# A change to a kernel

A Trainium2 kernel in raw Bass. Each change is traced through the code before it is run; then its result is given, and at the end why.

## The inputs

The reference program's inputs, by name, type and shape:

~~~text
x: float32 [2, 512, 144]
cond_1152: float32 [2, 144]
L0_cond_W_qkv: float32 [144, 432]
L0_cond_b_qkv: float32 [432]
L0_cond_W_proj: float32 [144, 144]
L0_cond_b_proj: float32 [144]
L0_cond_W_fc1: float32 [144, 576]
L0_cond_b_fc1: float32 [576]
L0_cond_W_fc2: float32 [576, 144]
L0_cond_b_fc2: float32 [144]
L0_cond_W_ada: float32 [144, 864]
L0_cond_b_ada: float32 [864]
L1_cond_qkv_w: float32 [144, 432]
L1_cond_qkv_b: float32 [432]
L1_cond_proj_w: float32 [144, 144]
L1_cond_proj_b: float32 [144]
L1_cond_fc1_w: float32 [144, 576]
L1_cond_fc1_b: float32 [576]
L1_cond_fc2_w: float32 [576, 144]
L1_cond_fc2_b: float32 [144]
L1_cond_ada_w: float32 [144, 864]
L1_cond_ada_b: float32 [864]
L2_cond_P: float32 [144, 64]
L2_cond_W: float32 [2016, 144]
L2_cond_b: float32 [2016]
L3_cond_w_adaln: float32 [144, 864]
L3_cond_b_adaln: float32 [864]
L3_cond_w_qkv: float32 [144, 432]
L3_cond_b_qkv: float32 [432]
L3_cond_w_proj: float32 [144, 144]
L3_cond_b_proj: float32 [144]
L3_cond_w_gate: float32 [144, 4]
L3_cond_w1: float32 [4, 144, 576]
L3_cond_b1: float32 [4, 576]
L3_cond_w2: float32 [4, 576, 144]
L3_cond_b2: float32 [4, 144]
~~~

## The kernel

This version passes the check below. Parts that the changes do not touch are left out, as marked.

~~~python
from contextlib import ExitStack
import concourse.bass as bass
from concourse import mybir
from concourse.alu_op_type import AluOpType as ALU
F32 = mybir.dt.float32
F32R = mybir.dt.float32r
ACT = mybir.ActivationFunctionType
AX = mybir.AxisListType
RED = bass.bass_isa.ReduceOp
B, L, C = 2, 512, 144
T = B * L // 128
H, D = 16, 9
FF = 4 * C
E = 4
NL = 3
TAIL = C - 128
ROT = 64
GR = 4
NG = H // GR
EPS = 1e-6
MC = [(0, 128), (128, 128), (256, 128), (384, 128), (512, 64)]
QC, KC, VC, PC, W1C = 0, 512, 1024, 1184, 1328
COLS = [W1C + FF, W1C + FF, W1C + E * FF + E]
GC = W1C + E * FF
NSQ = 16
TAYLOR = 12
EXPM_BANK = 5
MASKS_ON_ACT = 3
SCORES_AFTER = 6
UNITS = 4 * B * NG
def unit_of(v):
    return divmod(v, 4) if 0 <= v < UNITS else None
ROW_PERIOD, ROW_AT, DOTS_AT, UPDATE_AT = 6, 2, 3, 5
ROWS_IN_ATTENTION = (8 * 16 - UPDATE_AT - 1) // ROW_PERIOD + 1
ROWS_IN_MLP = 6
HEADS_ROW = ROT - 2 * T - ROWS_IN_MLP
HEADS_END = HEADS_ROW + 2 * T
FIRST_ROWS = HEADS_ROW - ROWS_IN_ATTENTION - ROWS_IN_MLP
def row_steps(n, m, at=ROW_AT):
    step, off = divmod(m - at, ROW_PERIOD)
    return [FIRST_ROWS + step] if n == 0 and off == 0 and 0 <= step < ROWS_IN_ATTENTION else []
def mlp_step(n, b, m):
    first = [HEADS_ROW - ROWS_IN_MLP, HEADS_END, None][n]
    place = {(0, 2): 0, (0, 4): 1, (1, 2): 2, (1, 4): 3, (2, 0): 4, (2, 1): 5}.get((b, m))
    return [] if first is None or place is None else [first + place]
def expm_steps(j):
    each = -(-(TAYLOR + NSQ) // (T + 1))
    return range(each * j, min(each * (j + 1), TAYLOR + NSQ))
def build(nc, t, out):
    with ExitStack() as ctx:
        def sb(name, shape, dt=F32):
            return ctx.enter_context(nc.sbuf_tensor(name, shape, dt))
        def sem(name):
            return ctx.enter_context(nc.semaphore(name))
        psum = ctx.enter_context(nc.psum_tensor("psum", [128, 8, 512], F32))
# ... lines 56 to 70 left out
        Pb = ws[:, 4096:8192].rearrange("p (n s q) -> p n s q", n=4, s=2)
        mt = sb("mt", [128, 2, 512])
        nmx = sb("nmx", [128, 2, 16])
        mhi = sb("mhi", [128, 2, 16], F32R)
        oT = sb("oT", [128, 2, 512])
        tBf = oT[:].rearrange("p s q -> p (s q)")
        rden = sb("rden", [128, 16])
        G = sb("G", [128, B, 5, 512])
        Gf = G[:].rearrange("p b m q -> p (b m q)")
        adaA = [Gf[:, 2368 * s:2368 * s + 1184] for s in range(2)]
        adaB = [Gf[0:17, 2368 * s + 1184:2368 * s + 2368] for s in range(2)]
        skA, skB = ws[:, 0:4096], ws[0:17, 4096:8192]
        hq = Gf[:, 0:T * 3 * C].rearrange("p (t c) -> p t c", t=T)
        prod = [ws[:, k * H * H * D:(k + 1) * H * H * D] for k in range(3)]
        hden = ws[:, 6912:6912 + T * H].rearrange("p (t h) -> p t h", t=T)
        hmax = ws[:, 7040:7040 + 2 * H].rearrange("p (t h) -> p t h", t=2)
        tmp = sb("tmp", [128, 4, 2 * C])
        acc = tmp[:].rearrange("p n c -> p (n c)").rearrange("p (t c) -> p t c", c=C)
        WA = sb("WA", [128, COLS[2]])
        WB = sb("WB", [96, COLS[2]], F32R)
        W2 = sb("W2", [128, E, 5, C])
        WAs = [WA, sb("WA1", [128, COLS[1]]), WA]
        WBs = [WB, sb("WB1", [96, COLS[1]], F32R), WB]
        W2s = [W2, sb("W21", [128, 1, 5, C]), W2]
        spare = W2[:, 1:E].rearrange("p e m c -> p (e m c)")
        raws = [spare, spare, ws[:, 4096:8192]]
        cA = sb("cA", [128, 4, B])
        cB = sb("cB", [17, 4, B])
        srepA = sb("srepA", [128, B, 128])
        srepB = sb("srepB", [17, B, 128])
        mod = sb("mod", [128, NL, 4, 2, B])
        gates = sb("gates", [128, NL, B, 2 * C])
        stats = sb("stats", [128, T, 6])
        mv = sb("mv", [128, T, 2])
        rstd = sb("rstd", [128, T])
        vare = sb("vare", [128, T])
        power = sb("power", [128, T + 1])
        sgn = sb("sgn", [ROT, ROT])
        thr = sb("thr", [128, NSQ])
        eye2 = sb("eye2", [128, 2 * ROT])
        skew = sb("skew", [128, ROT])
        skp = sb("skp", [128, 2, ROT])
        n1 = sb("n1", [128, 2])
        sq = sb("sq", [128, 3, NSQ])
        Rm = sb("Rm", [128, 2, ROT])
        Rk = sb("Rk", [128, 2, ROT])
        QA = sb("QA", [128, 2, C])
        vrow = sb("vrow", [128, C])
        vsq = sb("vsq", [128, C])
        qs = sb("qs", [128, 8])
        junk = sb("junk", [128, 2, C])
        tiny = sb("tiny", [128, 1])
        dots = sb("dots", [128, 2])
        ucol = sb("ucol", [128, 2])
        UTx = sb("UTx", [128, 224])
        RU = sb("RU", [128, C])
        MA = sb("MA", [128, B, C])
        MB = sb("MB", [96, B, C], F32R)
        hS = tBf.rearrange("p (n h k) -> p n h k", n=4, h=H)
        hO = tmp[:].rearrange("p n c -> p (n c)").rearrange("p (t c) -> p t c", c=C)
        Rm_flat = Rm[:].rearrange("p s n -> p (s n)")
        Rk_flat = Rk[:].rearrange("p s n -> p (s n)")
        MBf = tmp[0:96, 0, :].rearrange("p (b c) -> p b c", b=B)
        lg = sb("lg", [128, T, E])
        m1 = sb("m1", [128, T])
        ahead, tied = (mt[:, k, 0:T * E * E].rearrange("p (t e f) -> p t e f", t=T, e=E) for k in range(2))
        cnt = sb("cnt", [128, 2, T, E])
        cw = sb("cw", [128, T, E])
        den = sb("den", [128, T])
        filled = [sem(f"bank{k}_filled") for k in range(8)]
        drained = [sem(f"bank{k}_drained") for k in range(8)]
        const_in = sem("const_in")
        ada_in = [sem(f"ada{n}_in") for n in range(NL)]
        wa_in = [sem(f"weights{n}_in") for n in range(NL)]
        raw_in = [sem(f"tail_weights{n}_in") for n in range(NL)]
        wb_high = sem("wb_high")
        skew_in = sem("skew_in")
        x_in = sem("x_in")
        sgn_in = sem("sgn_in")
        basis_in = sem("basis_in")
        preset = sem("preset")
        silu_exp = sem("silu_exp")
        silu_done = sem("silu_done")
        wb_done = sem("wb_done")
        xe_nat = sem("xe_nat")
        xe_dup = sem("xe_dup")
        tB_done = sem("tB_done")
        hi_done = sem("hi_done")
        km_act = sem("km_act")
        km_pool = sem("km_pool")
        mt_done = sem("mt_done")
        x_done = sem("x_done")
        x_final = sem("x_final")
        norm_max = sem("norm_max")
        rm_init = sem("rm_init")
        rm_less_one = sem("rm_less_one")
        rowsum = sem("rowsum")
        vrow_ready = sem("vrow_ready")
        dots_done = sem("dots_done")
        reflector_done = sem("reflector_done")
        basis_updated = sem("basis_updated")
        var_done = sem("var_done")
        rstd_done = sem("rstd_done")
        kept_done = sem("kept_done")
        ut_done = sem("ut_done")
        m_done = sem("m_done")
        lg_exp = sem("lg_exp")
        hprod_done = sem("hprod_done")
        hsum_done = sem("hsum_done")
        hs_done = sem("hs_done")
        hp_done = sem("hp_done")
        ho_done = sem("ho_done")
        head_norm = sem("head_norm")
        lg_ready = sem("lg_ready")
        stored = sem("stored")
        dve_step = sem("dve_step")
        pool_step = sem("pool_step")
        ada_h = [t[f"ada{n}"] for n in range(NL)]
        block = ctx.enter_context(nc.Block())
        use = {}
        uses = [0] * 8
        def full(eng, job):
            k, n = use[job]
            eng.wait_ge(filled[k], n)
            return psum[:, k, :]
        def empty(job):
            return drained[use[job][0]]
        def evacuated(eng, job):
            k, n = use[job]
            eng.wait_ge(drained[k], n)
        def by_quarters(ap, s):
            return ap.rearrange("p (v u a) -> p a u v", v=4, u=4) if s == 3 else ap
        def in_order(ap, s):
            return ap.rearrange("p (a u v) -> p a u v", u=4, v=4) if s == 3 else ap
        @block.tensor
        def _(pe):
            def claim(job, k):
                if uses[k]:
                    pe.wait_ge(drained[k], uses[k])
                uses[k] += 1
                use[job] = (k, uses[k])
                return psum[:, k, :]
            def tail_mm(o, lhsT, rhs, stop=True):
                return pe.matmul(o, lhsT, rhs, start=False, stop=stop)
            def ada_vectors(n, part):
                if part == 0:
                    pe.wait_ge(ada_in[n], 32)
                    claim(("ada", n), 6)
                o = psum[:, 6, :]
                for kind in (2 * part, 2 * part + 1):
                    for ab, (c0, m) in enumerate(((0, 128), (128, 96))):
                        at = (kind * 2 + ab) * B
                        c = kind * 224 + c0
                        pe.matmul(o[0:m, at:at + B], adaA[n % 2][:, c:c + m], cA[:, 3, :], start=True, stop=False)
                        last = tail_mm(o[0:m, at:at + B], adaB[n % 2][:, c:c + m], cB[:, 3, :])
                if part == 1:
                    last.then_inc(filled[6], 1)
            def gate_vectors(n):
                for b in range(B):
                    k = 6 - 2 * b
                    o = claim(("gate", n, b), k)
                    pe.matmul(o[:, 0:2 * C], srepA[:, b, :], adaA[n % 2][:, 896:1184], start=True, stop=False)
                    tail_mm(o[:, 0:2 * C], srepB[:, b, :], adaB[n % 2][:, 896:1184]).then_inc(filled[k], 1)
            def generators(part):
                if part == 0:
                    pe.wait_ge(skew_in, 32)
                    claim("skew", 5)
                o = psum[:, 5, :]
                for j in range(ROT // 8 * part, ROT // 8 * (part + 1)):
                    pe.matmul(o[0:ROT, 2 * j:2 * j + 2], skA[:, j * ROT:(j + 1) * ROT], cA[:, 3, :], start=True, stop=False)
                    last = tail_mm(o[0:ROT, 2 * j:2 * j + 2], skB[:, j * ROT:(j + 1) * ROT], cB[:, 3, :])
                if part == 7:
                    last.then_inc(filled[5], 1)
            def exponential(k):
                if k == 0:
                    pe.wait_ge(rm_init, 1)
                o = claim(("expm", k), EXPM_BANK)
                if k:
                    evacuated(pe, ("expm", k - 1))
                for b in range(B):
                    rows = slice(64 * b, 64 * b + 64)
                    for s in range(2):
                        left = skp[rows, s, :] if k < TAYLOR else Rm[rows, 1 - s, :]
                        last = pe.matmul(o[rows, s * ROT:(s + 1) * ROT], left, Rm[rows, s, :], start=True, stop=True)
                last.then_inc(filled[EXPM_BANK], 1)
            def reflect_row(i):
                if i:
                    pe.wait_ge(basis_updated, i)
                o = claim(("house", i), 7)
                pe.matmul(o[:, 0:C - i], ident[0:ROT, i:i + 1].broadcast_to([ROT, 128]), QA[0:ROT, 0, i:C],
                          start=True, stop=True).then_inc(filled[7], 1)
            def subspace_map():
                pe.wait_ge(basis_updated, ROT)
                o = claim("UT", 6)
                pe.transpose(o[0:ROT, 0:64], QA[64:128, 0, 0:ROT], ident[64:128, 64:128])
                pe.transpose(o[0:ROT, 64:C], QA[0:80, 1, 0:ROT], ident[0:80, 0:80]).then_inc(filled[6], 1)
                pe.wait_ge(ut_done, 1)
                pe.wait_ge(rm_less_one, 1)
                o = claim("RU", 6)
                for b in range(B):
                    rows = slice(64 * b, 64 * b + 64)
                    last = pe.matmul(o[rows, 0:C], Rm[rows, 1, :], UTx[rows, 0:C], start=True, stop=True)
                last.then_inc(filled[6], 1)
                evacuated(pe, "RU")
                for b in range(B):
                    o = claim(("MA", b), 6)
                    rows = slice(64 * b, 64 * b + 64)
                    pe.matmul(o[:, 0:C], UTx[rows, 0:128], RU[rows, :], start=True, stop=True)
                    pe.matmul(o[0:96, C:2 * C], UTx[rows, 128:224], RU[rows, :], start=True, stop=True).then_inc(filled[6], 1)
            pe.wait_ge(const_in, 16 * 7)
            pe.wait_ge(silu_done, 1)
            def to_features(s):
                for half in range(2):
                    pe.wait_ge(xe_dup, 2 * (2 * s + half + 1))
                    o = claim(("tA", s, half), 2 * half)
                    for j in range(4):
                        last = pe.transpose(o[:, j * 128:(j + 1) * 128], xe[:, 4 * half + j, 0:128], ident[:])
                    last.then_inc(filled[2 * half], 1)
                    o = claim(("tB", s, half), 2 * half + 1)
                    for j in range(4):
                        last = pe.transpose(o[0:96, j * 128:(j + 1) * 128], xe[:, 4 * half + j, 128:224], ident[:])
                    last.then_inc(filled[2 * half + 1], 1)
            for i in range(FIRST_ROWS):
                if i == 0:
                    pe.wait_ge(basis_in, 16)
                    pe.wait_ge(const_in, 16 * 7)
                reflect_row(i)
                if i == 0:
                    pe.wait_ge(silu_done, 1)
                if i < 2:
                    ada_vectors(0, i)
                if i == 2:
                    gate_vectors(0)
                if i == 3:
                    to_features(0)
                if 3 <= i < 11:
                    generators(i - 3)
                for n in (1, 2):
                    if i == 9 + 2 * n:
                        ada_vectors(n, 0)
                        ada_vectors(n, 1)
                    if i == 10 + 2 * n:
                        gate_vectors(n)
            def ready(s, half):
                evacuated(pe, ("tA", s, half))
                pe.wait_ge(tB_done, 2 * s + half + 1)
            def token_major(name, s, wa, wb, width, banks):
                for pair in range(T // 2):
                    if pair % 2 == 0:
                        ready(s, pair // 2)
                    k = banks[pair % len(banks)]
                    o = claim((*name, pair), k)
                    for j in range(2):
                        tok = slice((2 * pair + j) * 128, (2 * pair + j + 1) * 128)
                        pe.matmul(o[:, j * width:(j + 1) * width], tA[:, tok], wa(pair // 2), start=True, stop=False)
                        last = tail_mm(o[:, j * width:(j + 1) * width], tB[:, tok], wb(pair // 2))
                    last.then_inc(filled[k], 1)
            def st_mm(n, i, kb, half):
                if kb == 0 and half == 0:
                    evacuated(pe, ("mt", n, i))
                claim(("st", n, i, kb, half), 2 * half)
                for s in range(2):
                    last = pe.matmul(psum[:, 2 * half + s, :], km[:, i % 3, 2 * s + half, kb * 128:(kb + 1) * 128],
                                     q2[:, i % 2, :], start=True, stop=True)
                last.then_inc(filled[2 * half], 1)
            def pv_mm(n, i, kb):
                if kb == 0:
                    claim(("pv", n, i), 6)
                unit = ((n // 2 * 8 + i) * 4 + kb) * 2
                for pr in range(2):
                    evacuated(pe, ("st", n, i, kb, pr))
                for c in range(GR):
                    pr, s = c % 2, c // 2
                    last = pe.matmul(psum[32 * c:32 * c + 32, 6, :], Vh[:, (i // NG) * 4 + kb, (i % NG) * GR + c, :],
                                     Pb[:, (unit + pr) % 4, s, :], start=(kb == 0), stop=(kb == 3))
                if kb == 3:
                    last.then_inc(filled[6], 1)
            def mx_mm(n, i, qt, j):
                for c in ((0, 2, 1, 3)[j],):
                    k = 4 + j % 2
                    o = claim(("mx", n, i, qt, c), k)
                    pe.matmul(o, q1[:, i % 2, qt * 128:(qt + 1) * 128], km[:, i % 3, c, :],
                              start=True, stop=True).then_inc(filled[k], 1)
                    for step in row_steps(n, (i * 4 + qt) * 4 + j):
                        reflect_row(step)
            def mt_mm(n, i):
                pe.wait_ge(mt_done, 2 * (n // 2 * 8 + i + 1))
                o = claim(("mt", n, i), 7)
                for qt in range(4):
                    last = pe.transpose(o[:, qt * 128:(qt + 1) * 128], mt[:, i % 2, qt * 128:(qt + 1) * 128], ident[:])
                last.then_inc(filled[7], 1)
            def ot_mm(n, i):
                evacuated(pe, ("pv", n, i))
                o = claim(("ot", n, i), 7)
                for qt in range(4):
                    last = pe.transpose(o[:, qt * 128:(qt + 1) * 128], oT[:, i % 2, qt * 128:(qt + 1) * 128], ident[:])
                last.then_inc(filled[7], 1)
            def hidden(n, e, b, s):
                ready(s, b)
                for m, (c0, w) in enumerate(MC):
                    k = m % 4
                    o = claim(("f1", n, e, b, m), k)
                    c = W1C + e * FF + c0
                    pe.matmul(o[0:w, :], WAs[n][:, c:c + w], tA[:, b * L:(b + 1) * L], start=True, stop=False)
                    tail_mm(o[0:w, :], WBs[n][:, c:c + w], tB[:, b * L:(b + 1) * L]).then_inc(filled[k], 1)
                    for step in mlp_step(n, b, m):
                        reflect_row(step)
# ... lines 378 to 392 left out
            def qk_mm(n, s, i, part):
                b, g = divmod(i, NG)
                o = claim(("qk", n, i, part), 7)
                c = (QC, KC)[part] + g * 128
                pe.matmul(o, WAs[n][:, c:c + 128], tA[:, b * L:(b + 1) * L], start=True, stop=False)
                tail_mm(o, WBs[n][:, c:c + 128], tB[:, b * L:(b + 1) * L]).then_inc(filled[7], 1)
# ... lines 399 to 482 left out
        def _(sp):
            sp.dma_start(QA[:], t["aug"]).then_inc(basis_in, 16)
            for name, dst in (("ident", ident[:]), ("neg_lo", neg_lo[:]), ("silu_fix", silu_fix[:]), ("tri", tri[:]),
                              ("condA", cA[:, 0, :]), ("condB", cB[:, 0, :]), ("thr", thr[:])):
                sp.dma_start(dst, t[name]).then_inc(const_in, 16)
            def vectors(n):
                sp.dma_start(adaA[n % 2], ada_h[n][0:128, :]).then_inc(ada_in[n], 16)
                sp.dma_start(adaB[n % 2], ada_h[n][128:145, :]).then_inc(ada_in[n], 16)
            def weights(n):
                sp.dma_start(WAs[n][:, 0:COLS[n]], t[f"wa{n}"]).then_inc(wa_in[n], 16)
                ne = E if n == NL - 1 else 1
                if n == NL - 1:
                    sp.wait_ge(wb_done, 2)
                sp.dma_start(W2s[n][:, 0:ne, :, :], t[f"w2{n}"]).then_inc(wa_in[n], 16)
            def tail_weights(n):
                sp.dma_start(raws[n][0:96, 0:COLS[n]], t[f"wb{n}"]).then_inc(raw_in[n], 16)
# ... lines 499 to 502 left out
            for name, dst in (("sgn", sgn[:]), ("eye2", eye2[:])):
                sp.dma_start(dst, t[name]).then_inc(sgn_in, 16)
            tail_weights(0)
            weights(0)
            vectors(1)
            for b in range(B):
                evacuated(sp, ("gate", 0, b))
            vectors(2)
            sp.wait_ge(wb_done, 1)
            tail_weights(1)
            weights(1)
            sp.wait_ge(x_done, 8)
            weights(2)
            sp.wait_ge(head_norm, B)
            tail_weights(2)
            for pair in range(T // 2):
                sp.wait_ge(x_final, pair + 1)
                sp.dma_start(out.rearrange("(t p) c -> p t c", p=128)[:, 2 * pair:2 * pair + 2, :],
                             x[:, 2 * pair:2 * pair + 2, :]).then_inc(stored, 16)
            sp.wait_ge(stored, 16 * (T // 2))
        @block.vector
        def _(dve):
            steps = [0]
            def then(ins):
                steps[0] += 1
                ins.then_inc(dve_step, 1)
                dve.wait_ge(dve_step, steps[0])
            dve.memset(mt[:], 0.0).then_inc(preset, 1)
            dve.memset(xe[:], 0.0).then_inc(preset, 1)
            dve.wait_ge(preset, 2)
            for k in range(3):
                at = 128 + 32 * k + TAIL
                dve.memset(xe[:, :, at:at + 1], 1.0).then_inc(preset, 1)
            dve.memset(UTx[:], 0.0).then_inc(preset, 1)
            dve.memset(tiny[:], 1e-15)
            dve.memset(power[:, 0:T], -0.5).then_inc(preset, 1)
            dve.memset(power[:, T:T + 1], 0.5).then_inc(preset, 1)
            dve.wait_ge(preset, 8)
            dve.wait_ge(silu_exp, 2)
            dve.tensor_scalar(cA[:, 2, :], cA[:, 1, :], 1.0, None, ALU.add)
            then(dve.tensor_scalar(cB[:, 2, :], cB[:, 1, :], 1.0, None, ALU.add))
            dve.reciprocal(cA[:, 2, :], cA[:, 2, :])
            then(dve.reciprocal(cB[:, 2, :], cB[:, 2, :]))
            dve.tensor_tensor(cA[:, 3, :], cA[:, 0, :], cA[:, 2, :], ALU.mult)
            then(dve.tensor_tensor(cB[:, 2, :], cB[:, 0, :], cB[:, 2, :], ALU.mult))
            then(dve.tensor_scalar(cB[:, 3, :], cB[:, 2, :], silu_fix[:, 0:1], silu_fix[:, 1:2], ALU.mult, ALU.add))
            dve.tensor_copy(srepA[:], cA[:, 3, :].unsqueeze(2).broadcast_to([128, B, 128]))
            dve.tensor_copy(srepB[:], cB[:, 3, :].unsqueeze(2).broadcast_to([17, B, 128])).then_inc(silu_done, 1)
            def ada_vectors(n):
                v = full(dve, ("ada", n))[:, 0:16].rearrange("p (k a b) -> p k a b", k=4, a=2)
                for kind in range(4):
                    dve.tensor_scalar(mod[:, n, kind, 0, :], v[:, kind, 0, :], float(kind % 2), None, ALU.add)
                    ins = dve.tensor_scalar(mod[0:96, n, kind, 1, :], v[0:96, kind, 1, :], float(kind % 2), None, ALU.add)
                ins.then_inc(empty(("ada", n)), 1)
            def gate_vectors(n):
                for b in range(B):
                    o = full(dve, ("gate", n, b))
                    dve.tensor_copy(gates[:, n, b, :], o[:, 0:2 * C]).then_inc(empty(("gate", n, b)), 1)
            def generators():
                dve.wait_ge(sgn_in, 32)
                o = full(dve, "skew")
                for b in range(B):
                    ins = dve.tensor_tensor(skew[64 * b:64 * b + 64, :], o[0:ROT, b:2 * ROT:2], sgn[:], ALU.mult)
                ins.then_inc(empty("skew"), 1)
                evacuated(dve, "skew")
                dve.tensor_reduce(n1[:, 0:1], skew[:], AX.X, ALU.add, apply_absolute_value=True).then_inc(rowsum, 1)
            def exponential_start():
                dve.wait_ge(norm_max, 1)
                then(dve.tensor_tensor(sq[:, 0], n1[:, 1:2].broadcast_to([128, NSQ]), thr[:], ALU.is_gt))
                dve.tensor_scalar(sq[:, 1], sq[:, 0], -1.0, 1.0, ALU.mult, ALU.add)
                then(dve.tensor_scalar(sq[:, 2], sq[:, 0], -0.5, 1.0, ALU.mult, ALU.add))
                w = NSQ
                while w > 1:
                    w //= 2
                    then(dve.tensor_tensor(sq[:, 2, 0:w], sq[:, 2, 0:w], sq[:, 2, w:2 * w], ALU.mult))
                then(dve.tensor_scalar(skp[:, 1, :], skew[:], sq[:, 2, 0:1], None, ALU.mult))
                dve.tensor_scalar(skp[:, 0, :], skp[:, 1, :], -1.0, None, ALU.mult)
                dve.tensor_copy(Rm_flat, eye2[:]).then_inc(rm_init, 1)
            def exponential(k):
                job = ("expm", k)
                o = full(dve, job)[:, 0:2 * ROT]
                if k < TAYLOR:
                    dve.scalar_tensor_tensor(Rm_flat, o, 1.0 / (TAYLOR - k), eye2[:], ALU.mult, ALU.add).then_inc(empty(job), 1)
                else:
                    dve.wait_ge(kept_done, k - TAYLOR + 1)
                    dve.scalar_tensor_tensor(Rm_flat, o, sq[:, 0, k - TAYLOR:k - TAYLOR + 1], Rk_flat,
                                             ALU.mult, ALU.add).then_inc(empty(job), 1)
            def exponential_end():
                evacuated(dve, ("expm", TAYLOR + NSQ - 1))
                dve.tensor_tensor(Rm_flat, Rm_flat, eye2[:], ALU.subtract).then_inc(rm_less_one, 1)
            def reflect_dots(i):
                dve.wait_ge(vrow_ready, i + 1)
                if i:
                    dve.wait_ge(basis_updated, i)
                for c in range(2):
                    ins = dve.tensor_tensor_reduce(out=junk[:, c, i:C], in0=QA[:, c, i:C], in1=vrow[:, i:C], scale=1.0,
                                                   scalar=0.0, op0=ALU.mult, op1=ALU.add, accum_out=dots[:, c:c + 1])
                ins.then_inc(dots_done, 1)
            def reflect_update(i):
                dve.wait_ge(reflector_done, i + 1)
                beta, den = qs[:, 3:4], qs[:, 4:5]
                alpha = vrow[:, i:i + 1]
                then(dve.tensor_scalar(den, alpha, beta, qs[:, 0:1], ALU.mult, ALU.subtract))
                dve.tensor_scalar(alpha, alpha, beta, None, ALU.subtract)
                dve.reciprocal(den, den)
                then(dve.scalar_tensor_tensor(ucol[:], QA[:, :, i], beta, dots[:], ALU.mult, ALU.subtract))
                then(dve.tensor_scalar(ucol[:], ucol[:], den, -1.0, ALU.mult, ALU.mult))
                for c in range(2):
                    ins = dve.scalar_tensor_tensor(QA[:, c, i:C], vrow[:, i:C], ucol[:, c:c + 1], QA[:, c, i:C], ALU.mult, ALU.add)
                ins.then_inc(basis_updated, 1)
            def subspace_map():
                o = full(dve, "UT")
                dve.tensor_copy(UTx[0:64, 0:C], o[0:ROT, 0:C])
                dve.tensor_copy(UTx[64:128, 0:C], o[0:ROT, 0:C]).then_inc(empty("UT"), 1)
                evacuated(dve, "UT")
                for k in range(1, 3):
                    ins = dve.tensor_copy(UTx[:, 128 + 32 * k:128 + 32 * k + TAIL], UTx[:, 128:C])
                ins.then_inc(ut_done, 1)
                o = full(dve, "RU")
                dve.tensor_copy(RU[:], o[:, 0:C]).then_inc(empty("RU"), 1)
                for b in range(B):
                    job = ("MA", b)
                    o = full(dve, job)
                    dve.tensor_copy(MA[:, b, :], o[:, 0:C])
                    dve.tensor_copy(MB[:, b, :], o[0:96, C:2 * C])
                    dve.tensor_copy(MBf[:, b, :], o[0:96, C:2 * C]).then_inc(empty(job), 1)
                    evacuated(dve, job)
                    dve.tensor_tensor(MB[64:96, b, :], MBf[64:96, b, :], MB[64:96, b, :].bitcast(F32), ALU.subtract).then_inc(m_done, 1)
            norms = [0]
            added = [0]
            def statistics(half):
                if added[0]:
                    dve.wait_ge(x_done, added[0])
                tiles = range(4 * half, 4 * half + 4)
                for tt in tiles:
                    ins = dve.bn_stats(stats[:, tt, :], x[:, tt, :])
                then(ins)
                for tt in tiles:
                    ins = dve.bn_aggr(mv[:, tt, :], stats[:, tt, :])
                then(ins)
                span = slice(4 * half, 4 * half + 4)
                dve.tensor_scalar(vare[:, span], mv[:, span, 1], EPS, None, ALU.add).then_inc(var_done, 1)
            def normalise(half):
                norms[0] += 1
                dve.wait_ge(rstd_done, norms[0])
                for tt in range(4 * half, 4 * half + 4):
                    dve.tensor_scalar(xe[:, tt, 0:C], x[:, tt, :], mv[:, tt, 0:1], rstd[:, tt:tt + 1],
                                      ALU.subtract, ALU.mult).then_inc(xe_nat, 1)
            def mains(s, n, kind):
                for half in range(2):
                    job = ("tA", s, half)
                    o = full(dve, job)
                    dst, o = by_quarters(tA[:, half * L:(half + 1) * L], s), in_order(o, s)
                    if kind is None:
                        ins = dve.tensor_copy(dst, o)
                    else:
                        ins = dve.tensor_scalar(dst, o, mod[:, n, kind + 1, 0, half:half + 1],
                                                mod[:, n, kind, 0, half:half + 1], ALU.mult, ALU.add)
                    ins.then_inc(empty(job), 1)
                    evacuated(dve, ("tB", s, half))
                    cols = slice(half * L, (half + 1) * L)
                    dve.tensor_tensor(tB[32:64, cols], tBf[32:64, cols], tB[32:64, cols].bitcast(F32),
                                      ALU.subtract).then_inc(tB_done, 1)
            def low_tail_weights(n):
                dve.wait_ge(raw_in[n], 16)
                dve.wait_ge(wb_high, n + 1)
                dve.tensor_tensor(WBs[n][64:96, 0:COLS[n]], raws[n][64:96, 0:COLS[n]],
                                  WBs[n][64:96, 0:COLS[n]].bitcast(F32), ALU.subtract).then_inc(wb_done, 1)
            for i in range(FIRST_ROWS):
                if i == 0:
                    dve.wait_ge(basis_in, 16)
                reflect_dots(i)
                if i == 2:
                    ada_vectors(0)
                    dve.wait_ge(x_in, 16)
                    statistics(0)
                    statistics(1)
                    normalise(0)
                    normalise(1)
                if i == 3:
                    gate_vectors(0)
                if i == 4:
                    mains(0, 0, 0)
                if i == 6:
                    low_tail_weights(0)
                if i == 11:
                    generators()
                for n in (1, 2):
                    if i == 10 + 2 * n:
                        ada_vectors(n)
                        gate_vectors(n)
                if i == 13:
                    dve.memset(ws[:, 0:4096], 0.0).then_inc(preset, 1)
                reflect_update(i)
            dve.memset(G[64:65, :, 4, :], 1.0).then_inc(preset, 1)
            def residual(name, n, which, half):
                for pair in (2 * half, 2 * half + 1):
                    job = (*name, pair)
                    o = full(dve, job)
                    gt = gates[:, n, half, which * C:(which + 1) * C].unsqueeze(1).broadcast_to([128, 2, C])
                    dve.tensor_tensor(tmp[:, pair, :].rearrange("p (j c) -> p j c", j=2),
                                      o[:, 0:2 * C].rearrange("p (j c) -> p j c", j=2), gt, ALU.mult).then_inc(empty(job), 1)
                    evacuated(dve, job)
                    xs = x[:, 2 * pair:2 * pair + 2, :].rearrange("p t c -> p (t c)")
                    dve.tensor_tensor(xs, xs, tmp[:, pair, :], ALU.add).then_inc(x_done, 1)
                    added[0] += 1
                    if which == 1:
                        for step in mlp_step(n, 2, pair):
                            reflect_dots(step)
                            reflect_update(step)
            def normalised(n, i):
                b, g = divmod(i, NG)
                job = ("ot", n, i)
                o = full(dve, job)
                then(dve.reciprocal(rden[:], o[:, D::32]))
                heads = o.rearrange("p (q c d) -> p q c d", q=4, c=GR)
                dst = xe[:, 4 * b:4 * b + 4, g * GR * D:(g + 1) * GR * D].rearrange("p q (c d) -> p q c d", c=GR)
                rd = rden[:].rearrange("p (q c) -> p q c", q=4)
                for qt in range(4):
                    ins = dve.tensor_tensor(dst[:, qt], heads[:, qt, :, 0:D], rd[:, qt].unsqueeze(2).broadcast_to([128, GR, D]), ALU.mult)
                ins.then_inc(empty(job), 1)
            def split(n, i, part):
                job = ("qk", n, i, part)
                o = full(dve, job)
                unit = n // 2 * 8 + i
                dve.wait_ge(hi_done, 2 * unit + 2 - part)
                if part == 1 and unit:
                    dve.wait_ge(km_act, MASKS_ON_ACT * unit)
                    dve.wait_ge(km_pool, (GR - MASKS_ON_ACT) * unit)
                dve.scalar_tensor_tensor(k_tmp[:] if part else q1[:, i % 2, :], hi_tmp[:, part, :].bitcast(F32),
                                         neg_lo[:, part:part + 1], o, ALU.mult, ALU.add).then_inc(empty(job), 1)
            def attention(n):
                split(n, 0, 1)
                split(n, 0, 0)
                for u in range(UNITS + SCORES_AFTER + 2):
# ... lines 738 to 753 left out
                    if part == 0 and 0 <= g - 1 < B * NG:
                        job = ("mt", n, g - 1)
                        o = full(dve, job)
                        dve.tensor_tensor(q2[:, (g - 1) % 2, :], q1[:, (g - 1) % 2, :].bitcast(F32), o, ALU.add).then_inc(empty(job), 1)
                normalised(n, B * NG - 1)
                dve.wait_ge(empty(("ot", n, B * NG - 1)), use[("ot", n, B * NG - 1)][1])
            def heads():
                exponential_start()
                def exponentials(j, part):
                    for k in expm_steps(j)[part:part + 1]:
                        exponential(k)
                for j in range(T + 1):
                    first, second = HEADS_ROW + 2 * j, HEADS_ROW + 2 * j + 1
                    if j < T:
                        reflect_dots(first)
                        S = hS[:, j % 4]
                        dve.wait_ge(hprod_done, 2 * (j + 1))
                        if j >= 4:
                            dve.wait_ge(ho_done, j - 3)
                        dve.tensor_reduce(S, prod[j % 2].rearrange("p (h k d) -> p h k d", h=H, k=H), AX.X, ALU.add).then_inc(hsum_done, 1)
                    exponentials(j, 0)
                    if j < T:
                        reflect_update(first)
                        dve.wait_ge(hsum_done, j + 1)
                        then(dve.tensor_reduce(hmax[:, j % 2], S, AX.X, ALU.max))
                        dve.tensor_tensor(S, S, hmax[:, j % 2].unsqueeze(2).broadcast_to([128, H, H]), ALU.subtract).then_inc(hs_done, 1)
                    t1 = j - 1
                    S1 = hS[:, t1 % 4]
                    if j >= 1:
                        dve.wait_ge(hp_done, t1 + 1)
                        dve.tensor_reduce(hden[:, t1], S1, AX.X, ALU.add)
                    if j < T:
                        reflect_dots(second)
                    if j >= 1:
                        pv = prod[2].rearrange("p (h d k) -> p h d k", h=H, d=D)
                        vv = hq[:, t1, 2 * C:3 * C].rearrange("p (k d) -> p d k", k=H)
                        if t1:
                            dve.wait_ge(ho_done, t1)
                        then(dve.tensor_tensor(pv, S1.unsqueeze(2).broadcast_to([128, H, D, H]),
                                               vv.unsqueeze(1).broadcast_to([128, H, D, H]), ALU.mult))
                    exponentials(j, 1)
                    if j < T:
                        reflect_update(second)
                    if j >= 1:
                        dve.reciprocal(hden[:, t1], hden[:, t1])
                        dve.tensor_reduce(hO[:, t1, :].rearrange("p (h d) -> p h d", h=H), pv, AX.X, ALU.add).then_inc(ho_done, 1)
                    exponentials(j, 2)
                    for k in expm_steps(j)[3:]:
# ... lines 802 to 817 left out
            for n in range(NL):
# ... lines 819 to 828 left out
                else:
                    attention(n)
                mains(s + 1, n, None)
                for half in range(B):
                    residual(("proj", n), n, 0, half)
# ... lines 834 to 849 left out
                else:
                    o = full(dve, "logits")
                    dve.tensor_copy(lg[:].rearrange("p t e -> p (t e)"), o[:, 0:T * E]).then_inc(empty("logits"), 1)
                    evacuated(dve, "logits")
                    then(dve.tensor_reduce(m1[:], lg[:], AX.X, ALU.max))
                    other = lg[:].unsqueeze(2).broadcast_to([128, T, E, E])
                    own = lg[:].unsqueeze(3).broadcast_to([128, T, E, E])
                    dve.tensor_tensor(ahead, other, own, ALU.is_gt)
                    then(dve.tensor_tensor(tied, other, own, ALU.is_equal))
                    then(dve.tensor_tensor(tied, tied, tri[:].unsqueeze(1).broadcast_to([128, T, E, E]), ALU.mult))
                    then(dve.tensor_tensor(ahead, ahead, tied, ALU.add))
                    then(dve.tensor_reduce(cnt[:, 0], ahead, AX.X, ALU.add))
                    then(dve.tensor_scalar(cnt[:, 0], cnt[:, 0], 1.5, None, ALU.is_lt))
                    dve.tensor_tensor(cw[:], lg[:], m1[:].unsqueeze(2).broadcast_to([128, T, E]), ALU.subtract).then_inc(lg_ready, 1)
                    dve.wait_ge(lg_exp, 1)
                    then(dve.tensor_tensor(cw[:], cnt[:, 1], cnt[:, 0], ALU.mult))
                    then(dve.tensor_reduce(den[:], cw[:], AX.X, ALU.add))
                    then(dve.reciprocal(den[:], den[:]))
                    then(dve.tensor_tensor(cw[:], cw[:], den[:].unsqueeze(2).broadcast_to([128, T, E]), ALU.mult))
                    for e in range(E):
                        for pair in range(T // 2):
                            job = ("f2", n, e, pair)
                            o = full(dve, job)
                            for j in range(2):
                                tt = 2 * pair + j
                                if e == 0:
                                    ins = dve.tensor_scalar(acc[:, tt, :], o[:, j * C:(j + 1) * C], cw[:, tt, e:e + 1], None, ALU.mult)
                                else:
                                    ins = dve.scalar_tensor_tensor(acc[:, tt, :], o[:, j * C:(j + 1) * C], cw[:, tt, e:e + 1],
                                                                   acc[:, tt, :], ALU.mult, ALU.add)
                            ins.then_inc(empty(job), 1)
                            evacuated(dve, job)
                            if e == E - 1:
                                gt = gates[:, n, pair // 2, C:2 * C].unsqueeze(1).broadcast_to([128, 2, C])
                                xs, ac = x[:, 2 * pair:2 * pair + 2, :], acc[:, 2 * pair:2 * pair + 2, :]
                                then(dve.tensor_tensor(ac, ac, gt, ALU.mult))
                                dve.tensor_tensor(xs, xs, ac, ALU.add).then_inc(x_final, 1)
                if n == 1:
                    for tt in range(T):
                        dve.tensor_copy(xe[:, tt, 0:C], x[:, tt, :]).then_inc(xe_nat, 1)
                    mains(6, n, None)
                    subspace_map()
                    for pair in range(T // 2):
                        job = ("rot", pair)
                        o = full(dve, job)
                        xs = x[:, 2 * pair:2 * pair + 2, :].rearrange("p t c -> p (t c)")
                        ins = dve.tensor_tensor(xs, xs, o[:, 0:2 * C], ALU.add).then_inc(empty(job), 1)
                    evacuated(dve, job)
        @block.scalar
        def _(act):
# ... lines 900 to 902 left out
            def reflect_row(i):
                job = ("house", i)
                o = full(act, job)
                if i:
                    act.wait_ge(basis_updated, i)
                act.activation(vrow[:, i:C], o[:, 0:C - i], ACT.Copy).then_inc(vrow_ready, 1)
                act.activation(vsq[:, i:C], o[:, 0:C - i], ACT.Square, bias=tiny[:], accum_out=qs[:, 0:1]).then_inc(empty(job), 1)
            def tails(s, n, kind):
                for half in range(2):
                    job = ("tB", s, half)
                    o = full(act, job)
                    for dst, rows in ((tB, slice(0, 96)), (tBf, slice(32, 64))):
                        d, r = by_quarters(dst[rows, half * L:(half + 1) * L], s), in_order(o[rows, :], s)
                        if kind is None:
                            ins = act.activation(d, r, ACT.Copy)
                        else:
                            ins = act.activation(d, r, ACT.Identity, scale=mod[rows, n, kind + 1, 1, half:half + 1],
                                                 bias=mod[rows, n, kind, 1, half:half + 1])
                    ins.then_inc(empty(job), 1)
            def out_copy(n, i):
                job = ("pv", n, i)
                act.activation(oT[:, i % 2, :], full(act, job), ACT.Copy).then_inc(empty(job), 1)
            def high(n, i, part):
                job = ("qk", n, i, part)
                o = full(act, job)
                if i:
                    evacuated(act, ("qk", n, i - 1, part))
                act.activation(hi_tmp[:, part, :], o, ACT.Copy).then_inc(hi_done, 1)
            def masks(n, i):
                evacuated(act, ("qk", n, i, 1))
                for c in range(MASKS_ON_ACT):
                    act.activation(km[:, i % 3, c, :], k_tmp[:], ACT.Copy, scale=neg_lo[:, 2 + c:3 + c]).then_inc(km_act, 1)
# ... lines 935 to 966 left out
                def kept(k):
                    if k >= TAYLOR:
                        evacuated(act, ("expm", k - 1))
                        act.activation(Rk_flat, Rm_flat, ACT.Copy, scale=sq[:, 1, k - TAYLOR:k - TAYLOR + 1]).then_inc(kept_done, 1)
# ... lines 971 to 984 left out
            def high_tail_weights(n):
                act.wait_ge(raw_in[n], 16)
                act.activation(WBs[n][:, 0:COLS[n]], raws[n][0:96, 0:COLS[n]], ACT.Copy).then_inc(wb_high, 1)
# ... lines 988 to 996 left out
            for n in range(NL):
# ... lines 998 to 1003 left out
                else:
                    attention(n)
                tails(s + 1, n, None)
                tails(s + 2, n, 2)
                if n == NL - 1:
# ... lines 1009 to 1024 left out
                if n == 1:
                    tails(6, n, None)
        @block.gpsimd
        def _(pool):
            raised = {}
            def signal(ins, s):
                raised[s.name] = raised.get(s.name, 0) + 1
                ins.then_inc(s, 1)
                pool.wait_ge(s, raised[s.name])
            halves = [0]
            def tail_copies(half, job=None):
                if job == "heads":
                    pool.wait_ge(head_norm, half + 1)
                elif job:
                    evacuated(pool, job)
                else:
                    halves[0] += 1
                    pool.wait_ge(xe_nat, 4 * halves[0])
                rows = xe[:, 4 * half:4 * half + 4, :]
                for k in range(1, 3):
                    at = 128 + 32 * k
                    signal(pool.tensor_copy(rows[:, :, at:at + TAIL], rows[:, :, 128:C]), xe_dup)
            def max_rows(n, i):
                for c in (1, 3):
                    evacuated(pool, ("mx", n, i, 3, c))
                m = nmx[:, i % 2, :]
                signal(pool.tensor_copy(mhi[:, i % 2, :], m), pool_step)
                signal(pool.tensor_copy(mt[:, i % 2, 27::32], mhi[:, i % 2, :].bitcast(F32)), mt_done)
                signal(pool.tensor_tensor(mt[:, i % 2, 28::32], m, mhi[:, i % 2, :].bitcast(F32), ALU.subtract), mt_done)
            norms = [0]
            def rstds():
                for half in range(B):
                    norms[0] += 1
                    pool.wait_ge(var_done, norms[0])
                    span = slice(4 * half, 4 * half + 4)
                    signal(pool.tensor_tensor(rstd[:, span], vare[:, span], power[:, span], ALU.pow), rstd_done)
                for half in range(B):
                    tail_copies(half)
            def masks(n, i):
                evacuated(pool, ("qk", n, i, 1))
                if i >= 3:
                    for pr in range(2):
                        evacuated(pool, ("st", n, i - 3, 3, pr))
                for c in range(MASKS_ON_ACT, GR):
                    signal(pool.tensor_scalar(km[:, i % 3, c, :], k_tmp[:], neg_lo[:, 2 + c:3 + c], None, ALU.mult), km_pool)
            def attention(n):
                masks(n, 0)
# ... lines 1072 to 1084 left out
                def products(j, half):
                    if half == 0:
                        evacuated(pool, ("hqkv", j))
                        if j >= 2:
                            pool.wait_ge(hsum_done, j - 1)
                    hh = slice(half * H // 2, (half + 1) * H // 2)
                    q, k = (hq[:, j, p * C:(p + 1) * C].rearrange("p (h d) -> p h d", h=H) for p in range(2))
                    pj = prod[j % 2].rearrange("p (h k d) -> p h k d", h=H, k=H)[:, hh]
                    signal(pool.tensor_tensor(pj, q[:, hh].unsqueeze(2).broadcast_to([128, H // 2, H, D]),
                                              k.unsqueeze(1).broadcast_to([128, H // 2, H, D]), ALU.mult), hprod_done)
# ... lines 1095 to 1106 left out
            def reflector(i):
                sigma, root, sign2, beta = (qs[:, c:c + 1] for c in range(4))
                alpha = vrow[:, i:i + 1]
                pool.wait_ge(vrow_ready, i + 1)
                if i:
                    pool.wait_ge(basis_updated, i)
                signal(pool.tensor_scalar(sign2, alpha, 0.0, -2.0, ALU.is_ge, ALU.mult), pool_step)
                evacuated(pool, ("house", i))
                signal(pool.tensor_tensor(root, sigma, power[:, T:T + 1], ALU.pow), pool_step)
                signal(pool.tensor_scalar(beta, sign2, 1.0, root, ALU.add, ALU.mult), reflector_done)
            for i in range(FIRST_ROWS):
                reflector(i)
# ... lines 1119 to 1142 left out
def constants():
# ... lines 1144 to 1157 left out
    eye2 = np.tile(np.eye(ROT, dtype=np.float32), (2, 2))
# ... lines 1159 to 1167 left out
    def with_bias(w, b):
        return np.concatenate([w, b.reshape(1, -1)], 0)
    def cols_tail3(w):
        o = np.zeros((w.shape[0], 224), np.float32)
        o[:, :128] = w[:, :128]
        for k in range(3):
            o[:, 128 + 32 * k:144 + 32 * k] = w[:, 128:]
        return o
    def rows_tail3(w):
        o = np.zeros((96, w.shape[1]), np.float32)
        for k in range(3):
            o[32 * k:32 * k + 17] = w[128:145]
        return o
    def qkv(w):
        q, k, vv = (w[:, j * C:(j + 1) * C].reshape(-1, H, D) for j in range(3))
        oq = np.zeros((w.shape[0], H, 32), np.float32)
        ok = np.zeros((w.shape[0], H, 32), np.float32)
        for j in range(3):
            oq[:, :, j * D:(j + 1) * D] = q
            ok[:, :, j * D:(j + 1) * D] = k
        ok[C, :, 27:29] = 1
        ov = np.zeros((w.shape[0], H, D + 1), np.float32)
        ov[:, :, :D] = vv
        ov[C, :, D] = 1
        return [o.reshape(w.shape[0], -1) for o in (oq, ok, ov)]
    def fc2(ws, bs):
        o = np.zeros((128, len(ws), 5, C), np.float32)
        for e, (w, b) in enumerate(zip(ws, bs)):
            for m, (c0, n) in enumerate(MC):
                o[:n, e, m] = w[c0:c0 + n]
            o[64, e, 4] = b
        return o
# ... lines 1200 to 1233 left out
def kernel(**inputs):
    import concourse.bacc as bacc
    from concourse.bass_utils import run_bass_kernel_spmd
    arrays = lay_out(inputs)
    nc = bacc.Bacc("TRN2", target_bir_lowering=False, num_devices=1)
    t = {k: nc.dram_tensor(f"in_{k}", z.shape, F32, kind="ExternalInput").ap() for k, z in arrays.items()}
    out = nc.dram_tensor("x_out", (B * L, C), F32, kind="ExternalOutput").ap()
    build(nc, t, out)
    r = run_bass_kernel_spmd(nc, [{f"in_{k}": z for k, z in arrays.items()}], core_ids=[0])
    return r.results[0]["x_out"].reshape(B, L, C)
~~~

## The check

Each version is built for the chip and then run in the instruction-level simulator with its race detector on. The run must end, and the outputs must be finite and agree with the reference within bounds. A version can fail by a data race, a semaphore race, a deadlock, NaN or inf, wrong values, a read of memory that it has not written, or a refusal by the build. The simulator fills memory that was never written with NaN and refuses most reads of bytes that still belong to an earlier tile.

## Change 1, to the kernel above

~~~diff
--- before.py
+++ after.py
@@ -168,6 +168,7 @@
         vrow_ready = sem("vrow_ready")
         dots_done = sem("dots_done")
         reflector_done = sem("reflector_done")
+        row_updated = sem("row_updated")
         basis_updated = sem("basis_updated")
         var_done = sem("var_done")
         rstd_done = sem("rstd_done")
@@ -255,7 +256,7 @@
                 last.then_inc(filled[EXPM_BANK], 1)
             def reflect_row(i):
                 if i:
-                    pe.wait_ge(basis_updated, i)
+                    pe.wait_ge(row_updated, i)
                 o = claim(("house", i), 7)
                 pe.matmul(o[:, 0:C - i], ident[0:ROT, i:i + 1].broadcast_to([ROT, 128]), QA[0:ROT, 0, i:C],
                           start=True, stop=True).then_inc(filled[7], 1)
@@ -600,16 +601,17 @@
                 ins.then_inc(dots_done, 1)
             def reflect_update(i):
                 dve.wait_ge(reflector_done, i + 1)
+                dve.wait_ge(dots_done, i + 1)
                 beta, den = qs[:, 3:4], qs[:, 4:5]
                 alpha = vrow[:, i:i + 1]
-                then(dve.tensor_scalar(den, alpha, beta, qs[:, 0:1], ALU.mult, ALU.subtract))
-                dve.tensor_scalar(alpha, alpha, beta, None, ALU.subtract)
+                dve.tensor_scalar(den, alpha, beta, qs[:, 0:1], ALU.mult, ALU.subtract)
+                then(dve.scalar_tensor_tensor(ucol[:], QA[:, :, i], beta, dots[:], ALU.mult, ALU.subtract))
                 dve.reciprocal(den, den)
-                then(dve.scalar_tensor_tensor(ucol[:], QA[:, :, i], beta, dots[:], ALU.mult, ALU.subtract))
+                then(dve.tensor_scalar(alpha, alpha, beta, None, ALU.subtract))
                 then(dve.tensor_scalar(ucol[:], ucol[:], den, -1.0, ALU.mult, ALU.mult))
-                for c in range(2):
-                    ins = dve.scalar_tensor_tensor(QA[:, c, i:C], vrow[:, i:C], ucol[:, c:c + 1], QA[:, c, i:C], ALU.mult, ALU.add)
-                ins.then_inc(basis_updated, 1)
+                for c, done in ((0, row_updated), (1, basis_updated)):
+                    dve.scalar_tensor_tensor(QA[:, c, i:C], vrow[:, i:C], ucol[:, c:c + 1], QA[:, c, i:C],
+                                             ALU.mult, ALU.add).then_inc(done, 1)
             def subspace_map():
                 o = full(dve, "UT")
                 dve.tensor_copy(UTx[0:64, 0:C], o[0:ROT, 0:C])
~~~

### Trace

**1. The hunks in order.**
- Hunk 1 adds a semaphore `row_updated`.
- Hunk 2 changes the tensor queue's `reflect_row(i)`: the wait before its matmul is on `row_updated >= i` instead of `basis_updated >= i`. It touches `QA[0:ROT, 0, i:C]` and bank 7.
- Hunk 3a adds `dve.wait_ge(dots_done, i + 1)` to `reflect_update`.
- Hunk 3b reorders the five small vector operations on `den` (qs column 4), `alpha` (vrow column i) and `ucol`, and moves which of them carry `then`.
- Hunk 3c gives each of the two QA updates its own increment: c=0 raises `row_updated`, c=1 raises `basis_updated`.

**2. The new semaphore.** The printed list holds 8 filled, 8 drained, const_in, nine in the three input lists, and 42 single names, 68 in all. One more makes 69, against the 256 semaphores the Trainium skill's overview gives per NeuronCore, of which some are reserved. It is raised only by the c=0 update on the vector queue and awaited only on the tensor queue. No second source of increments can satisfy the wait.

**3. Counts of `row_updated`.** Row 0 has no wait (`if i:`). Update 0 raises it to 1, and row 1 waits for 1. For row 40, updates 0 to 39 have raised it to 40. For row 63 the wait is 63, and updates 0 to 62 supply that. Each update raises each of the two semaphores once, so `subspace_map`, which waits `basis_updated >= ROT`, still sees 64 after update 63. The counts agree.

**4. What row i reads on the tensor queue.** The matmul takes `QA[0:ROT, 0, i:C]` and the constant `ident`. Is every byte written before `row_updated` reaches i? The c=0 update of i-1 writes `QA[:, 0, i-1:C]` and carries that increment itself, so it fires on completion. The c=1 update may still be running, but it reads and writes `QA[:, 1, i-1:C]`, another 144 elements of each partition. It also reads `vrow` and `ucol`, which the matmul does not touch. The read is disjoint from everything still in flight.

**5. What else the old wait gave the tensor queue.** `basis_updated >= i` said that the whole of update i-1 was over. `row_updated >= i` says the same except for the c=1 instruction. Would a later tensor instruction overwrite or read what that instruction touches? Tensor writes go to PSUM only, and the c=1 update has only SBUF operands. `subspace_map` does read `QA[0:80, 1, 0:ROT]`, but waits on `basis_updated` at ROT itself. Nothing printed on that queue needed the lost part.

**6. The scalar engine behind the earlier matmul.** Row i's product can now fill bank 7 while the c=1 update of i-1 still reads `vrow[:, i-1:C]`. Can `vrow` be overwritten too early? The scalar `reflect_row` does `o = full(act, job)` and then `if i: act.wait_ge(basis_updated, i)` before the Copy into `vrow[:, i:C]`. That wait covers the c=1 read. The Square follows it in the queue, so `qs[:, 0:1]` is not rewritten before the old sigma was read by the first operation of update i-1. The hazard is closed by the scalar engine's own wait, not by the tensor one.

**7. Pool.** `reflector(i)` waits `vrow_ready >= i+1` and `basis_updated >= i`, then writes qs columns 2, 1 and 3. Vector reads of beta in update i-1 lie before its last increment. For the current row, `reflector_done >= i+1` comes after Pool's read of alpha, so the vector write of alpha is ordered behind it.

**8. Write after read on QA by the tensor queue.** Update i writes `QA[:, 0, i:C]`. It follows `reflector_done >= i+1`, which follows `evacuated(pool, ("house", i))`, which follows the scalar read of the filled bank. The matmul of row i was complete by then.

**9. The added `dots_done` wait.** Could it hang? `reflect_dots(i)` raises it once, on the second reduction. In the first loop, dots(i) is issued before update(i). In `residual`, the two stand next to each other. In `heads`, the order is dots(first), update(first), dots(second), update(second). Value i+1 is therefore reached from instructions already issued. Part of the attention loop is left out, and its order is not shown; `DOTS_AT = 3` precedes `UPDATE_AT = 5` in each period of 6. No new dependence cycle appears.

**10. The reordered operations, with neighbours.** The Trainium skill's VectorE page warns that the pipeline drain does not make a same-engine read after write safe, and names a semaphore as one remedy. Each pair is therefore checked.
- Operation 1, `tensor_scalar(den, alpha, beta, qs[:, 0:1], ...)`, has no wait after it. Operation 2, `scalar_tensor_tensor(ucol[:], QA[:, :, i], beta, dots[:], ...)`, reads no den and no alpha, and writes ucol. The two are independent.
- Operation 2 reads dots. Formerly the `then` on operation 1 stood between. Is the read still ordered? The wait on `dots_done >= i+1` is ahead of both operations and is raised by the later reduction. The c=0 reduction sits before it on the strict-FIFO vector queue. Covered.
- Operation 2 reads `QA[:, :, i]`, both halves. `reflect_dots(i)` waited `basis_updated >= i`, raised by the second update, behind the first in the same queue.
- `reciprocal(den, den)` reads the den of operation 1. The `then` on operation 2 waits for an instruction issued after operation 1.
- `then(tensor_scalar(alpha, alpha, beta, ...))` overwrites alpha. Operation 1 read the original alpha before, so `den` is still alpha·beta − sigma. The dots reductions that also read `vrow[:, i:C]` are complete by `dots_done`.
- `then(tensor_scalar(ucol[:], ucol[:], den, -1.0, ...))` reads ucol, waited for directly, and den as a pointer scalar. The reciprocal lies just before the alpha operation whose completion was awaited.
- The two QA updates read the new alpha through `vrow[:, i:C]` and ucol as a scalar, each behind a `then`.

**11. Reuse across rows.** Operation 2 of row i writes ucol while the previous updates may read it? `basis_updated >= i` was awaited in `reflect_dots(i)`, after both reads. `den` was last read by the final small operation of row i-1, which carries `then`.

**12. Arithmetic and legality.** Row by row, the values are those of the earlier order: ucol = (QA·beta − dots)·(1/den)·(−1), with alpha − beta in vrow. No operand form is new; the same instructions appear with the same shapes, all in SBUF at partition 0. The `then` count stays at three per update, and `steps[0]` counts them itself.

**13. Weighing.** No fault was found. The riskiest new access is the matmul of row i reading `QA[0:ROT, 0, i:C]` while the c=1 update of row i-1 still runs. It is closed by the c=0 update's own increment of `row_updated`, with `act.wait_ge(basis_updated, i)` guarding `vrow`. The next riskiest is the read of dots without an intervening `then`, closed by `dve.wait_ge(dots_done, i + 1)`. The forecast is that the version passes.

Verdict before the run: it passes the check (chance of passing: 95 in 100).

### Result

The version passed the check.

## Why change 1 passed

A near version failed with a data race:

~~~text
RaceCondition: Single-core race (core 0)
READ(dots) without proper synchronization with prior op WRITE(dots) which is DVE instruction #19, but this READ is only synchronized with DVE instructions through #18.
Prior Instruction I-3306 : DVE TENSOR_TENSOR_REDUCE wait:S[vrow_ready]>=1 out=[dt.float32@junk_set:[[288, 128], [1, 144]], dt.float32@dots_set:[[2, 128], [1, 1]]] in=[dt.float32@QA_set:[[288, 128], [1, 144]], dt.float32@vrow_set:[[144, 128], [1, 144]], 0, 1] isa_opcode=174 verify=True op_name=TENSOR_TENSOR_REDUCE rd1_en=True subdim=0 shape=CustomDveShape.TTSS imm2=0.0 row=1 perf_max=0 stateful=False 
[cut]
~~~

From that version to this one:

~~~diff
--- before.py
+++ after.py
@@ -602,4 +602,5 @@
             def reflect_update(i):
                 dve.wait_ge(reflector_done, i + 1)
+                dve.wait_ge(dots_done, i + 1)
                 beta, den = qs[:, 3:4], qs[:, 4:5]
                 alpha = vrow[:, i:i + 1]
~~~

The place that could most easily have broken is the moved `then(dve.scalar_tensor_tensor(ucol[:], QA[:, :, i], beta, dots[:], ALU.mult, ALU.subtract))`. In the kernel before the change, the `then` on the `den` operation stood ahead of it. That `dve_step` wait also covered the earlier `tensor_tensor_reduce` writes of `dots`. The change removes that `then`, so the wait no longer protects the read.

The line that replaces it is `dve.wait_ge(dots_done, i + 1)`. The increment `ins.then_inc(dots_done, 1)` sits on the c=1 reduction, and the c=0 reduction precedes it on the same queue.

The near version differs only by lacking that wait. Its message names the write of `dots` by DVE instruction #19, I-3306, with `vrow_ready` >= 1 and the full width of 144, so it is a reduction of row 0. The read was synchronized only through #18. The reader is cut off; the only read of `dots` in the printed code is the `ucol` operation. `reflector_done` could not help, because Pool's `reflector` never waits on `dots_done`.

The deciding rule fits the message: a same-engine read on the vector engine needs a wait or an explicit drain that covers the write. The Trainium skill's VectorE page also says the drain does not make such a read safe, but it measured one intervening DVE operation removing the staleness. The near version has the `den` operation between, so message and page differ in strictness. Neither version's chip behaviour was run.

The trace in hindsight. The forecast was right. Step 10 decided it: it asked whether the read of `dots` was still ordered once "the `then` on operation 1" no longer stood between, and closed it with the added wait. Step 13 ranked that read second.

The recount gives 8 + 8 + 1 + 9 + 42 = 68 semaphores, 69 with the new one, and three `then` calls per update both before and after.

Step 9 rested partly on left-out attention lines, inferring the order from `DOTS_AT` and `UPDATE_AT`. It did not mention that the vector calls for the MLP rows of `mlp_step` with b of 0 or 1 are left out as well. The pass settles in the simulator that the added wait does not hang and that the reordered arithmetic stays within bounds. It settles nothing about the chip.

To carry over. When a completion wait between vector operations is moved or dropped, list every earlier write and read on that engine which the wait also covered, and find for each later operation that reads or overwrites those bytes (a later read matters only against a write), the read of `dots` here, another wait or an explicit drain that covers the earlier one.
